# Re-interleaving the last channel group's rounding, converting and transposing with the first three FFN tiles, on GpSimd, ScalarE and TensorE

A Trainium2 kernel in raw Bass, reviewed for correctness before it was run.

## The reference

~~~python
import numpy as np
import jax
import jax.numpy as jnp
def _softmax(x, axis=-1):
    return jax.nn.softmax(x, axis=axis)
def _gelu(x):
    return jax.nn.gelu(x, approximate=True)
def _silu(x):
    return jax.nn.silu(x)
def _sigmoid(x):
    return jax.nn.sigmoid(x)
def _layernorm(x, axis=-1, eps=1e-05):
    m = jnp.mean(x, axis=axis, keepdims=True)
    v = jnp.var(x, axis=axis, keepdims=True)
    return (x - m) / jnp.sqrt(v + eps)
def _scatter_add(tgt, idx, src, axis=0):
    return tgt.at[idx].add(src)
def _segment_sum(src, seg, n):
    return jax.ops.segment_sum(src, seg, n)
kernel_name = 'mk_adaln_ffn_d1_seqx_r8_f404a4'
def setup_inputs(seed: int=0):
    np.random.seed(seed)
    _w = jnp.asarray
    def _rec_inputs():
        import jax
        import jax.numpy as jnp
        _rk = jax.random.key(seed)
        x = -0.000125 + 0.9999 * jax.random.normal(jax.random.fold_in(_rk, 1), (128, 32, 512), jnp.float32)
        _lenS = 32 - jax.random.randint(jax.random.fold_in(_rk, 7), (128,), 0, max(1, 32 // 4) + 1, jnp.int32)
        _lenS2 = 32 - jax.random.randint(jax.random.fold_in(_rk, 8), (128,), 0, max(1, 32 // 4) + 1, jnp.int32)
        cond_128 = 0.0061147 + 1.02565 * jax.random.normal(jax.random.fold_in(_rk, 11), (128, 128), jnp.float32)
        fside_S_0 = -0.022604 + 0.987366 * jax.random.normal(jax.random.fold_in(_rk, 12), (32,), jnp.float32)
        return (x, cond_128, fside_S_0)
    x, cond_128, fside_S_0 = _rec_inputs()
    def _L0_cond_setup():
        import jax, jax.numpy as jnp
        import numpy as np
        from jax import lax
        N, C_IN, L = (32, 32, 512)
        C_OUT, K, GROUPS = (32, 9, 4)
        C_DIM, PAD, STRIDE = (128, 4, 1)
        key = jax.random.key(seed)
        k1, k2, k3, k4, k5 = jax.random.split(key, 5)
        x = jax.random.normal(k1, (N, C_IN, L), dtype=jnp.float32)
        c = jax.random.normal(k2, (N, C_DIM), dtype=jnp.float32)
        weight = jax.random.normal(k3, (C_OUT, C_IN // GROUPS, K), dtype=jnp.float32)
        c_weight = jax.random.normal(k4, (C_OUT, C_DIM), dtype=jnp.float32)
        bias = jax.random.normal(k5, (C_OUT,), dtype=jnp.float32)
        return {'x': x, 'c': c, 'weight': weight, 'c_weight': c_weight, 'bias': bias}
    _L0_cond_all = _L0_cond_setup()
    _L0_cond_in = {k: v for k, v in _L0_cond_all.items() if k in ('weight', 'c_weight')}
    del _L0_cond_all
    def _L0_ffn_setup():
        import jax, jax.numpy as jnp
        import numpy as np
        HIDDEN = 512
        INTER = 1376
        B, S = (2, 256)
        QMAX = 127.0
        def fake_quant(t, axis):
            s = jnp.max(jnp.abs(t), axis=axis, keepdims=True) / QMAX
            s = jnp.maximum(s, 1e-08)
            q = jnp.clip(jnp.round(t / s), -QMAX - 1.0, QMAX) * s
            return t + jax.lax.stop_gradient(q - t)
        def qlinear(x, w):
            xq = fake_quant(x, axis=-1)
            wq = fake_quant(w, axis=1)
            return jnp.einsum('bsh,oh->bso', xq, wq)
        key = jax.random.key(seed)
        k0, k1, k2, k3 = jax.random.split(key, 4)
        x = jax.random.normal(k0, (B, S, HIDDEN), dtype=jnp.float32)
        sc_h = 1.0 / np.sqrt(HIDDEN)
        sc_i = 1.0 / np.sqrt(INTER)
        w_gate = jax.random.normal(k1, (INTER, HIDDEN), dtype=jnp.float32) * sc_h
        w_up = jax.random.normal(k2, (INTER, HIDDEN), dtype=jnp.float32) * sc_h
        w_down = jax.random.normal(k3, (HIDDEN, INTER), dtype=jnp.float32) * sc_i
        return {'x': x, 'w_gate': w_gate, 'w_up': w_up, 'w_down': w_down}
    _L0_ffn_all = _L0_ffn_setup()
    _L0_ffn_in = {k: v for k, v in _L0_ffn_all.items() if k in ('w_gate', 'w_up', 'w_down')}
    del _L0_ffn_all
    return {'x': x, 'cond_128': cond_128, 'fside_S_0': fside_S_0, 'L0_cond_weight': _L0_cond_in['weight'], 'L0_cond_c_weight': _L0_cond_in['c_weight'], 'L0_ffn_w_gate': _L0_ffn_in['w_gate'], 'L0_ffn_w_up': _L0_ffn_in['w_up'], 'L0_ffn_w_down': _L0_ffn_in['w_down']}
def reference(x, cond_128, fside_S_0, L0_cond_weight, L0_cond_c_weight, L0_ffn_w_gate, L0_ffn_w_up, L0_ffn_w_down):
    import jax
    import jax.numpy as jnp
    def _L0_cond_ref(x, c, weight, c_weight, bias):
        import jax, jax.numpy as jnp
        import numpy as np
        from jax import lax
        N, C_IN, L = (32, 32, 512)
        C_OUT, K, GROUPS = (32, 9, 4)
        C_DIM, PAD, STRIDE = (128, 4, 1)
        out = lax.conv_general_dilated(x, weight, window_strides=(STRIDE,), padding=[(PAD, PAD)], dimension_numbers=('NCH', 'OIH', 'NCH'), feature_group_count=GROUPS)
        ctx = jnp.einsum('nd,od->no', c, c_weight)
        out = out + ctx[:, :, None] + bias[None, :, None]
        return out
    def _L0_ffn_ref(x, w_gate, w_up, w_down):
        import jax, jax.numpy as jnp
        import numpy as np
        HIDDEN = 512
        INTER = 1376
        B, S = (2, 256)
        QMAX = 127.0
        def fake_quant(t, axis):
            s = jnp.max(jnp.abs(t), axis=axis, keepdims=True) / QMAX
            s = jnp.maximum(s, 1e-08)
            q = jnp.clip(jnp.round(t / s), -QMAX - 1.0, QMAX) * s
            return t + jax.lax.stop_gradient(q - t)
        def qlinear(x, w):
            xq = fake_quant(x, axis=-1)
            wq = fake_quant(w, axis=1)
            return jnp.einsum('bsh,oh->bso', xq, wq)
        gate = qlinear(x, w_gate)
        up = qlinear(x, w_up)
        h = jax.nn.silu(gate) * up
        return qlinear(h, w_down)
    x = x + _L0_ffn_ref(_L0_cond_ref(x, cond_128, L0_cond_weight, L0_cond_c_weight, fside_S_0), L0_ffn_w_gate, L0_ffn_w_up, L0_ffn_w_down)
    return x
_drawn_inputs = setup_inputs
def setup_inputs(seed=0):
    import zlib
    import numpy as np
    out = dict(_drawn_inputs(seed))
    spreads = {}
    factors = {}
    for name, (base, spread) in spreads.items():
        noise = np.random.default_rng([zlib.crc32(name.encode()), seed]).standard_normal(out[name].shape)
        drawn = base * np.exp(spread * noise) if base else spread * noise
        out[name] = jnp.asarray(drawn.astype(out[name].dtype))
    for name, factor in factors.items():
        out[name] = (out[name] * factor).astype(out[name].dtype)
    return out
~~~

## The kernel before

This version deadlocked:

~~~text
DeadlockException: Deadlock detected!
simulate(): machine quiescent with 52 timeline(s) still parked — deadlock:
  core 0 I-1545: parked on SemWait { wait: SyncWait { sync_type: semaphore, id: 146, ant_name: Some("silu_scaled"), wait_mode: sem_ge_imm, wait_value: Some(1), wait_reg: None }, receive_overhead_ns: 7 }
  core 0 I-1548: parked on DeviceAcquire { device: Engine { engine: DVE, component: WAIT_STAGE }, role: OTHER, parts: DeviceParts { mask: 65535, mode: 0 } }
  core 0 I-3041: parked on DeviceAcquire { device: Engine { engine: PE, component: WAIT_STAGE }, role: OTHER, parts: DeviceParts { mask: 65535, mode: 0 } }
  core 0 I-3041: parked on SemWait { wait: SyncWait { sync_type: semaphore, id: 147, ant_name: Some("h_ready"), wait_mode: sem_ge_imm, wait_value: Some(1), wait_reg: None }, receive_overhead_ns: 29 }
  core 0 I-3042: parked on DeviceAcquire { device: Engine { engine: PE, component: WAIT_STAGE }, role: OTHER, parts: DeviceParts { mask: 65535, mode: 0 } }
  core 0 I-3043: parked on DeviceAcquire { device: Engine { engine: PE, component: WAIT_STAGE }, role: OTHER, parts: DeviceParts { mask: 65535, mode: 0 } }
  core 0 I-3044: parked on DeviceAcquire { device: Engine { engine: PE, component: WAIT_STAGE }, role: OTHER, parts: DeviceParts { mask: 65535, mode: 0 } }
  core 0 I-3046: parked on DeviceAcquire { device: Engine { engine: PE, component: WAIT_STAGE }, role: OTHER, parts: DeviceParts { mask: 65535, mode: 0 } }
[cut]
~~~

~~~python
from contextlib import ExitStack
import concourse.bass as bass
from concourse import mybir
ALU = mybir.AluOpType
ACT = mybir.ActivationFunctionType
F32 = mybir.dt.float32
BF16 = mybir.dt.bfloat16
AX_X = mybir.AxisListType.X
P = 128
QMAX = 127.0
SMALLEST_SCALE = 1e-8
MAGIC = 12582912.0
PAD = 4
def adaln_ffn(nc, x, x_blocks, cond_ctx_bias, taps_wide, w_gate_up, w_down, out):
    N, C, L = x.shape
    BLOCK = 4 * PAD
    CI = P // BLOCK
    GROUPS = C // CI
    INTER = w_gate_up.shape[0]
    assert N == P and CI == 8 and L == 512
    KT = L // P
    JT = -(-INTER // P)
    TAIL = INTER - (JT - 1) * P
    REACH = BLOCK + 2 * PAD
    BLOCKS = x_blocks.shape[2]
    SPAN = 512 // CI
    SPANS = L // SPAN
    PER_SPAN = SPAN // BLOCK
    LEAST = 16
    LEFT = LEAST - 2 * PAD
    WIDTH = LEFT + REACH
    SLOTS = GROUPS * SPANS
    assert BLOCKS == L // BLOCK + 1 and taps_wide.shape == (CI, C * WIDTH + BLOCK - 1)
    TPG = CI * P
    TILES = C
    PIECES = ((0, 512), (512, 512), (1024, INTER - 1024))
    NP = len(PIECES)
    H_BUFS, SG_BUFS, HQ_BUFS, HQT_BUFS, XO_BUFS = 3, 2, 2, 4, 4
    LAG = 3
    with ExitStack() as ctx:
        def sb(name, shape, dt=F32):
            return ctx.enter_context(nc.sbuf_tensor(name, shape, dt))
        def sem(name):
            return ctx.enter_context(nc.semaphore(name))
        xq_t = sb("xq_t", [P, KT, C * N], BF16)
        wgu_t = sb("wgu_t", [P, 2, KT, INTER], BF16)
        wd_t = sb("wd_t", [P, JT, L], BF16)
        wd_scale_row = sb("wd_scale_row", [P, L])
        gu_scale_row = sb("gu_scale_row", [P, 2, INTER])
        sg_mem = sb("sg_mem", [P, SG_BUFS * INTER])
        slab0 = sb("slab0", [P, BLOCKS * N])
        slab1 = sb("slab1", [P, BLOCKS * N])
        y_mem = sb("y_mem", [P, 2 * CI * L])
        w_mem = sb("w_mem", [P, KT * INTER])
        xo_mem = sb("xo_mem", [P, XO_BUFS * L])
        toeplitz = sb("toeplitz", [P, GROUPS, CI, WIDTH])
        ident = sb("ident", [P, P])
        ident_bf = sb("ident_bf", [P, P], BF16)
        small_sb = sb("small_sb", [P, N + 2 * C])
        silu_trial = sb("silu_trial", [P, 1])
        shift = sb("shift", [P, C])
        gu_max = sb("gu_max", [P, JT, 2])
        gu_scale = sb("gu_scale", [P, JT, 2])
        gu_inv = sb("gu_inv", [P, JT, 2])
        d_max = sb("d_max", [P, KT])
        d_scale = sb("d_scale", [P, KT])
        d_inv = sb("d_inv", [P, KT])
        y_part = sb("y_part", [P, 2, CI, SPANS // 2])
        y_max = sb("y_max", [P, 2, CI])
        x_scale = sb("x_scale", [P, C])
        x_inv = sb("x_inv", [P, C])
        h_max = sb("h_max", [P, C])
        h_scale = sb("h_scale", [P, C])
        h_inv = sb("h_inv", [P, C])
        slabs = [slab0[:, :].rearrange("p (b n) -> p b n", n=N), slab1[:, :].rearrange("p (b n) -> p b n", n=N)]
        y = [y_mem[:, b * CI * L:(b + 1) * CI * L].rearrange("p (c l) -> p c l", c=CI) for b in range(2)]
        w_in = w_mem[:, 0:4 * 2 * L].rearrange("p (s m l) -> p s m l", s=4, m=2)
        wd_in = [w_mem[:, INTER * i:INTER * (i + 1)] for i in (3, 0, 1, 2)]
        assert 3 * INTER >= 4 * 2 * L
        wq = sg_mem[:, 0:2 * L].bitcast(BF16).rearrange("p (s m l) -> p s m l", s=2, m=2)
        wdq = sg_mem[:, :].bitcast(BF16)[:, 0:INTER]
        yq = xo_mem[:, :].bitcast(BF16).rearrange("p (c l) -> p c l", c=CI)
        HQ_WORDS = JT * P // 2
        assert H_BUFS * INTER <= BLOCKS * N and (HQ_BUFS + HQT_BUFS) * HQ_WORDS + 2 * L <= KT * INTER
        h = [slab0[:, b * INTER:(b + 1) * INTER] for b in range(H_BUFS)]
        sg = [sg_mem[:, b * INTER:(b + 1) * INTER] for b in range(SG_BUFS)]
        hq = [w_mem[:, b * HQ_WORDS:(b + 1) * HQ_WORDS].bitcast(BF16) for b in range(HQ_BUFS)]
        hq_t = [w_mem[:, b * HQ_WORDS:(b + 1) * HQ_WORDS].bitcast(BF16).rearrange("p (j n) -> p j n", n=P)
                for b in range(HQ_BUFS, HQ_BUFS + HQT_BUFS)]
        down_out = w_mem[:, KT * INTER - 2 * L:KT * INTER].rearrange("p (b l) -> p b l", b=2)
        xo = xo_mem[:, :].rearrange("p (c l) -> p c l", c=XO_BUFS)
        banks = [ctx.enter_context(nc.psum_tensor(f"bank{i}", [P, 512], F32)) for i in range(8)]
        conv_bank = banks[0:4]
        w_bank, xq_bank = banks[4:6], banks[6:8]
        gate_bank, up_bank, down_bank = banks[0:3], banks[3:6], banks[6:8]
        def halves(bank):
            return bank[:, :].bitcast(BF16)
        small_in = sem("small_in")
        taps_in = sem("taps_in")
        first_blocks_in = sem("first_blocks_in")
        slab_in = [[sem(f"slab_in{b}_half{n}") for n in range(2)] for b in range(2)]
        w_tile_in = [sem(f"w_tile_in{s}") for s in range(4)]
        wd_tile_in = [sem(f"wd_tile_in{o}") for o in range(KT)]
        ident_step = sem("ident_step")
        ctx_done = sem("ctx_done")
        shift_ready = sem("shift_ready")
        conv_done = sem("conv_done")
        y_ready = sem("y_ready")
        y_part_ready = sem("y_part_ready")
        y_max_ready = sem("y_max_ready")
        x_scale_ready = sem("x_scale_ready")
        x_inv_ready = sem("x_inv_ready")
        y_rounded = sem("y_rounded")
        yq_ready = sem("yq_ready")
        xq_turned = sem("xq_turned")
        xq_copied = sem("xq_copied")
        gu_max_ready = sem("gu_max_ready")
        gu_scale_ready = sem("gu_scale_ready")
        gu_inv_ready = sem("gu_inv_ready")
        gate_rounded = sem("gate_rounded")
        up_rounded = sem("up_rounded")
        wq_ready = sem("wq_ready")
        w_turned = sem("w_turned")
        w_copied = sem("w_copied")
        d_max_ready = sem("d_max_ready")
        d_scale_ready = sem("d_scale_ready")
        d_inv_ready = sem("d_inv_ready")
        d_rounded = sem("d_rounded")
        wdq_ready = sem("wdq_ready")
        pad_zero = sem("pad_zero")
        gate_done = sem("gate_done")
        up_done = sem("up_done")
        gate_scaled = sem("gate_scaled")
        silu_done = sem("silu_done")
        silu_scaled = sem("silu_scaled")
        h_ready = sem("h_ready")
        h_max_ready = sem("h_max_ready")
        h_scale_ready = sem("h_scale_ready")
        h_inv_ready = sem("h_inv_ready")
        h_rounded = sem("h_rounded")
        hq_ready = sem("hq_ready")
        hq_turned = [sem(f"hq_turned{b}") for b in range(HQT_BUFS)]
        down_done = sem("down_done")
        down_scaled = sem("down_scaled")
        out_ready = sem("out_ready")
        residual_in = [sem(f"residual_in{t}") for t in range(XO_BUFS)]
        stored = [sem(f"stored{t}") for t in range(XO_BUFS)]
        GATE_UP_SLOTS = [0, 2, 3, 5, 6, 8, 9, 11, 12, 14, 16]
        DOWN_SLOTS = [20, 22, 24, 26]
        ROUND, CONVERT, TURN, COPY = 1, 2, 4, 5
        def weights_at(slots, q, lag):
            return slots.index(q - lag) if q - lag in slots else None
        ROUND_SLOTS = [[SPANS * (g + 1) + 3 * c // 4 for c in range(CI)] for g in range(GROUPS)]
        def channels_at(q, lag):
            return [(g, c) for g in range(GROUPS) for c in range(CI) if ROUND_SLOTS[g][c] + lag == q]
        ROW_PARTS = ((0, 4), (4, 8), (8, JT))
        XQ_USES = [(at, "scales of w_gate_up", part, m)
                   for part, slots in enumerate(((6, 7), (12, 15), (18, 19))) for m, at in enumerate(slots)]
        for g in range(GROUPS):
            first = SPANS * (g + 1)
            if g == GROUPS - 1:
                XQ_USES += [(first + 4, "scales of w_down", g, 0)]
            XQ_USES += [(first + at, "tokens", g, p) for p, at in enumerate((5, 6, 8, 9))]
        XQ_USES.sort(key=lambda use: use[0])
        def turned_uses(g, p):
            return [use[1:] for use in XQ_USES].index(("tokens", g, p)) + 1
        def row_uses(p):
            return max(n + 1 for n, use in enumerate(XQ_USES) if use[1] == "scales of w_gate_up" and use[2] == p)
        def xq_uses_at(q, lag):
            return [n for n, use in enumerate(XQ_USES) if use[0] + lag == q]
        assert not xq_uses_at(SLOTS - 1, 0)
        W_USES = JT + 2 * KT
        def rows(j):
            return P if j < JT - 1 else TAIL
        block = ctx.enter_context(nc.Block())
        @block.sync
        def _(sp):
            def load_slab(g, n):
                if g >= 2 and not n:
                    sp.wait_ge(conv_done, SPANS * (g - 1))
                half = BLOCKS // 2 + 1
                blocks = slice(half, BLOCKS) if n else slice(0, half)
                sp.dma_start(slabs[g % 2][:, blocks, :], x_blocks[g, :, blocks, :]).then_inc(slab_in[g % 2][n], 16)
            def load_w(j):
                if j >= 4:
                    sp.wait_ge(wq_ready, j - 3)
                r = rows(j)
                sp.dma_start(w_in[0:r, j % 4, :, :], w_gate_up[P * j:P * j + r, :, :]).then_inc(w_tile_in[j % 4], 16)
            def load_w_down(o):
                sp.dma_start(wd_in[o], w_down[P * o:P * (o + 1), :]).then_inc(wd_tile_in[o], 16)
            first = PER_SPAN * 2 + 1
            sp.dma_start(slabs[0][:, 0:first, :], x_blocks[0, :, 0:first, :]).then_inc(first_blocks_in, 16)
            sp.dma_start(slabs[0][:, first:BLOCKS // 2 + 1, :], x_blocks[0, :, first:BLOCKS // 2 + 1, :])\
                .then_inc(slab_in[0][0], 16)
            load_w(0)
            load_w(1)
            load_slab(0, 1)
            load_w(2)
            load_w(3)
            load_w(4)
            load_slab(1, 0)
            load_w(5)
            load_w(6)
            load_slab(1, 1)
            load_w(7)
            load_slab(2, 0)
            load_w(8)
            load_slab(2, 1)
            load_w(9)
            load_w(10)
            load_w_down(0)
            load_slab(3, 0)
            sp.wait_ge(wq_ready, JT)
            load_w_down(1)
            load_w_down(2)
            load_slab(3, 1)
            load_w_down(3)
            def load_residual(i):
                sp.dma_start(xo[:, i % XO_BUFS, :], x[:, i, :]).then_inc(residual_in[i % XO_BUFS], 16)
            def turn_hq(i):
                sp.wait_ge(hq_ready, i + 1)
                if i >= HQT_BUFS:
                    sp.wait_ge(down_done, i - HQT_BUFS + 1)
                sp.dma_start_transpose(hq_t[i % HQT_BUFS], hq[i % HQ_BUFS]).then_inc(hq_turned[i % HQT_BUFS], 16)
            def store(i):
                sp.wait_ge(out_ready, i + 1)
                sp.dma_start(out[:, i, :], xo[:, i % XO_BUFS, :]).then_inc(stored[i % XO_BUFS], 16)
            sp.wait_ge(xq_turned, len(XQ_USES))
            for i in range(XO_BUFS):
                load_residual(i)
            sp.wait_ge(pad_zero, HQ_BUFS)
            for i in range(1, TILES + 1):
                turn_hq(i - 1)
                if i >= LAG + 1:
                    store(i - LAG - 1)
                if i > XO_BUFS:
                    sp.wait_ge(stored[(i - 1) % XO_BUFS], 16 * ((i - 1) // XO_BUFS))
                    load_residual(i - 1)
            for i in range(TILES - LAG, TILES):
                store(i)
            for b in range(XO_BUFS):
                sp.wait_ge(stored[b], 16 * (TILES // XO_BUFS))
        @block.gpsimd
        def _(pool):
            pool.memset(ident[:, :], 0.0).then_inc(ident_step, 1)
            pool.memset(ident_bf[:, :], 0.0).then_inc(ident_step, 1)
            pool.wait_ge(ident_step, 2)
            for m in (ident, ident_bf):
                pool.affine_select(out=m[:, :], in_=m[:, :], compare_op=ALU.not_equal, fill=1.0, base=0,
                                   pattern=[[-1, P]], channel_multiplier=1).then_inc(ident_step, 1)
            def round_gate(j):
                r = rows(j)
                pool.wait_ge(gu_inv_ready, j + 1)
                wj = w_in[0:r, j % 4, 0, :]
                pool.tensor_scalar(wj, wj, gu_inv[0:r, j, 0:1], MAGIC, ALU.mult, ALU.add).then_inc(gate_rounded, 1)
            def convert_gate_up(j):
                r = rows(j)
                pool.wait_ge(gate_rounded, j + 1)
                pool.wait_ge(up_rounded, j + 1)
                if j >= 2:
                    pool.wait_ge(w_turned, j - 1)
                pool.tensor_scalar(wq[0:r, j % 2, :, :], w_in[0:r, j % 4, :, :], -MAGIC, 1.0, ALU.add,
                                   ALU.mult).then_inc(wq_ready, 1)
            def round_down(o):
                pool.wait_ge(d_inv_ready, o + 1)
                pool.tensor_scalar(wd_in[o], wd_in[o], d_inv[:, o:o + 1], MAGIC, ALU.mult, ALU.add)\
                    .then_inc(d_rounded, 1)
            def convert_down(o):
                pool.wait_ge(d_rounded, o + 1)
                pool.wait_ge(w_turned, JT + 2 * o)
                pool.tensor_scalar(wdq, wd_in[o], -MAGIC, 1.0, ALU.add, ALU.mult).then_inc(wdq_ready, 1)
            def convert_y(g, c):
                n = CI * g + c
                pool.wait_ge(y_rounded, n + 1)
                if g:
                    pool.wait_ge(xq_turned, turned_uses(g - 1, c // 2))
                pool.tensor_scalar(yq[:, c, :], y[g % 2][:, c, :], -MAGIC, 1.0, ALU.add, ALU.mult)\
                    .then_inc(yq_ready, 1)
            def zero_pad(b):
                pool.wait_ge(wdq_ready, KT)
                pool.memset(hq[b][:, INTER:JT * P], 0.0).then_inc(pad_zero, 1)
            for q in range(SLOTS + SPANS):
                for g, c in channels_at(q, 1):
                    convert_y(g, c)
                j = weights_at(GATE_UP_SLOTS, q, CONVERT)
                if j is not None:
                    convert_gate_up(j)
                j = weights_at(GATE_UP_SLOTS, q, ROUND)
                if j is not None:
                    round_gate(j)
                o = weights_at(DOWN_SLOTS, q, CONVERT)
                if o is not None:
                    convert_down(o)
                o = weights_at(DOWN_SLOTS, q, ROUND)
                if o is not None:
                    round_down(o)
            for b in range(HQ_BUFS):
                zero_pad(b)
            def scale_silu(i, p):
                at, n = PIECES[p]
                s = sg[i % SG_BUFS][:, at:at + n]
                if i == 0:
                    pool.wait_ge(xq_copied, row_uses(p))
                pool.wait_ge(silu_done, NP * i + p + 1)
                pool.tensor_tensor(s, s, gu_scale_row[:, 1, at:at + n], ALU.mult).then_inc(silu_scaled, 1)
            def add_residual(i):
                t = i % XO_BUFS
                pool.wait_ge(residual_in[t], 16 * (i // XO_BUFS + 1))
                pool.wait_ge(down_scaled, i + 1)
                pool.tensor_tensor(xo[:, t, :], xo[:, t, :], down_out[:, i % 2, :], ALU.add).then_inc(out_ready, 1)
            for i in range(TILES):
                scale_silu(i, 0)
                if i >= LAG + 1:
                    add_residual(i - LAG - 1)
                scale_silu(i, 1)
                scale_silu(i, 2)
            for i in range(TILES - LAG - 1, TILES):
                add_residual(i)
        @block.scalar
        def _(act):
            act.dma_start(small_sb[:, :], cond_ctx_bias).then_inc(small_in, 16)
            act.dma_start(toeplitz[:, :, :, :].rearrange("p g c o -> p (g c o)"),
                          bass.AP(taps_wide.tensor, 0, [[taps_wide.shape[1], CI], [1, BLOCK], [1, C * WIDTH]]))\
                .then_inc(taps_in, 16)
            act.wait_ge(small_in, 16)
            act.activation(silu_trial[:, :], small_sb[:, 0:1], ACT.Silu)
            def round_up(j):
                r = rows(j)
                act.wait_ge(gu_inv_ready, j + 1)
                wj = w_in[0:r, j % 4, 1, :]
                act.activation(wj, wj, ACT.Copy, bias=MAGIC, scale=gu_inv[0:r, j, 1:2]).then_inc(up_rounded, 1)
            def round_y(g, c):
                yc = y[g % 2][:, c, :]
                act.wait_ge(x_inv_ready, g + 1)
                act.activation(yc, yc, ACT.Copy, bias=MAGIC, scale=x_inv[:, CI * g + c:CI * g + c + 1])\
                    .then_inc(y_rounded, 1)
            def copy_gate_up(j):
                r = rows(j)
                act.wait_ge(w_turned, j + 1)
                src = halves(w_bank[j % 2]).rearrange("p (m k r) -> p m k r", m=2, k=KT)
                act.activation(wgu_t[:, :, :, P * j:P * j + r].rearrange("p m k r -> p (m k) r"),
                               src[:, :, :, 0:r].rearrange("p m k r -> p (m k) r"), ACT.Copy).then_inc(w_copied, 1)
            def copy_down(o):
                cols = slice(P * o, P * (o + 1))
                n = JT + 2 * o
                act.wait_ge(w_turned, n + 1)
                act.activation(wd_t[:, 0:8, cols],
                               halves(w_bank[n % 2]).rearrange("p (j r) -> p j r", j=8), ACT.Copy).then_inc(w_copied, 1)
                act.wait_ge(w_turned, n + 2)
                rest = halves(w_bank[(n + 1) % 2]).rearrange("p (j r) -> p j r", j=8)
                act.activation(wd_t[:, 8:JT - 1, cols], rest[:, 0:JT - 9, :], ACT.Copy)
                act.activation(wd_t[0:TAIL, JT - 1, cols], rest[0:TAIL, JT - 9, :], ACT.Copy).then_inc(w_copied, 1)
            def copy_xq(n):
                _, kind, g, p = XQ_USES[n]
                act.wait_ge(xq_turned, n + 1)
                bank = xq_bank[n % 2]
                if kind == "scales of w_gate_up":
                    first, last = P * ROW_PARTS[g][0], min(P * ROW_PARTS[g][1], INTER)
                    act.activation(gu_scale_row[:, p, first:last], bank[:, 0:last - first], ACT.Copy).then_inc(xq_copied, 1)
                elif kind == "scales of w_down":
                    act.activation(wd_scale_row[:, :], bank[:, :], ACT.Copy).then_inc(xq_copied, 1)
                else:
                    at = TPG * g + 2 * P * p
                    act.activation(xq_t[:, :, at:at + 2 * P], halves(bank).rearrange("p (k t) -> p k t", k=KT),
                                   ACT.Copy).then_inc(xq_copied, 1)
            for q in range(SLOTS):
                for n in xq_uses_at(q, 1):
                    copy_xq(n)
                j = weights_at(GATE_UP_SLOTS, q, COPY)
                if j is not None:
                    copy_gate_up(j)
                o = weights_at(DOWN_SLOTS, q, COPY)
                if o is not None:
                    copy_down(o)
                for g, c in channels_at(q, 0):
                    round_y(g, c)
                j = weights_at(GATE_UP_SLOTS, q, ROUND)
                if j is not None:
                    round_up(j)
            def silu(i, p):
                at, n = PIECES[p]
                s = sg[i % SG_BUFS][:, at:at + n]
                act.wait_ge(gate_scaled, NP * i + p + 1)
                act.activation(s, s, ACT.Silu, scale=x_scale[:, i:i + 1]).then_inc(silu_done, 1)
            def round_h(i):
                hi = h[i % H_BUFS]
                act.wait_ge(h_inv_ready, i + 1)
                act.activation(hi, hi, ACT.Copy, bias=MAGIC, scale=h_inv[:, i:i + 1]).then_inc(h_rounded, 1)
            def convert_h(i):
                act.wait_ge(h_rounded, i + 1)
                if i == 0:
                    act.wait_ge(wdq_ready, KT)
                if i >= HQ_BUFS:
                    act.wait_ge(hq_turned[(i - HQ_BUFS) % HQT_BUFS], 16 * ((i - HQ_BUFS) // HQT_BUFS + 1))
                act.activation(hq[i % HQ_BUFS][:, 0:INTER], h[i % H_BUFS], ACT.Copy, bias=-MAGIC).then_inc(hq_ready, 1)
            for i in range(TILES):
                for q in range(SLOTS + 3 * i, SLOTS + 3 * i + 3):
                    for g, c in channels_at(q, 0):
                        round_y(g, c)
                    for n in xq_uses_at(q, 0):
                        copy_xq(n)
                silu(i, 0)
                silu(i, 1)
                if i:
                    round_h(i - 1)
                silu(i, 2)
                if i:
                    convert_h(i - 1)
            round_h(TILES - 1)
            convert_h(TILES - 1)
        @block.vector
        def _(dve):
            def scale_of(top, scale, top_ready, scale_ready, n):
                dve.wait_ge(top_ready, n)
                dve.tensor_scalar(scale, top, 1.0 / QMAX, SMALLEST_SCALE, ALU.mult, ALU.max).then_inc(scale_ready, 1)
            def inverse_of(scale, inv, scale_ready, inv_ready, n):
                dve.wait_ge(scale_ready, n)
                dve.reciprocal(inv, scale).then_inc(inv_ready, 1)
            def weights(q, step):
                if q in GATE_UP_SLOTS:
                    j = GATE_UP_SLOTS.index(q)
                    r = rows(j)
                    if step == 0:
                        dve.wait_ge(w_tile_in[j % 4], 16 * (j // 4 + 1))
                        dve.tensor_reduce(gu_max[0:r, j, :], w_in[0:r, j % 4, :, :], AX_X, ALU.max,
                                          apply_absolute_value=True).then_inc(gu_max_ready, 1)
                    elif step == 1:
                        scale_of(gu_max[0:r, j, :], gu_scale[0:r, j, :], gu_max_ready, gu_scale_ready, j + 1)
                    else:
                        inverse_of(gu_scale[0:r, j, :], gu_inv[0:r, j, :], gu_scale_ready, gu_inv_ready, j + 1)
                elif q in DOWN_SLOTS:
                    o = DOWN_SLOTS.index(q)
                    if step == 0:
                        dve.wait_ge(wd_tile_in[o], 16)
                        dve.tensor_reduce(d_max[:, o:o + 1], wd_in[o], AX_X, ALU.max,
                                          apply_absolute_value=True).then_inc(d_max_ready, 1)
                    elif step == 1:
                        scale_of(d_max[:, o:o + 1], d_scale[:, o:o + 1], d_max_ready, d_scale_ready, o + 1)
                    else:
                        inverse_of(d_scale[:, o:o + 1], d_inv[:, o:o + 1], d_scale_ready, d_inv_ready, o + 1)
            def add_shift(q):
                g, i = divmod(q, SPANS)
                if i == 0 and g >= 2:
                    dve.wait_ge(yq_ready, CI * (g - 1))
                dve.wait_ge(conv_done, q + 1)
                dve.tensor_tensor(y[g % 2][:, :, SPAN * i:SPAN * (i + 1)],
                                  conv_bank[q % 4][:, :].rearrange("p (c l) -> p c l", c=CI),
                                  shift[:, CI * g:CI * (g + 1)].unsqueeze(2).broadcast_to([P, CI, SPAN]),
                                  ALU.add).then_inc(y_ready, 1)
            def fold_y(q):
                g, i = divmod(q, SPANS)
                dve.wait_ge(y_ready, q + 1)
                dve.tensor_reduce(y_part[:, g % 2, :, i // 2:i // 2 + 1], y[g % 2][:, :, SPAN * (i - 1):SPAN * (i + 1)],
                                  AX_X, ALU.max, apply_absolute_value=True).then_inc(y_part_ready, 1)
            def group_scales(g):
                cols = slice(CI * g, CI * (g + 1))
                dve.wait_ge(y_part_ready, SPANS // 2 * (g + 1))
                dve.tensor_reduce(y_max[:, g % 2, :], y_part[:, g % 2, :, :], AX_X, ALU.max).then_inc(y_max_ready, 1)
                scale_of(y_max[:, g % 2, :], x_scale[:, cols], y_max_ready, x_scale_ready, g + 1)
                inverse_of(x_scale[:, cols], x_inv[:, cols], x_scale_ready, x_inv_ready, g + 1)
            for q in range(SLOTS):
                if q == 0:
                    dve.wait_ge(small_in, 16)
                    dve.wait_ge(ctx_done, 1)
                    dve.tensor_tensor(shift[:, :], xq_bank[0][:, 0:C], small_sb[:, N + C:N + 2 * C],
                                      ALU.add).then_inc(shift_ready, 1)
                    dve.wait_ge(shift_ready, 1)
                    add_shift(q)
                    for step in range(3):
                        weights(q, step)
                    continue
                weights(q, 0)
                add_shift(q)
                weights(q, 1)
                if q % SPANS == SPANS - 1:
                    fold_y(q)
                elif q % 2 == 0 and q % SPANS:
                    fold_y(q - 1)
                weights(q, 2)
                if q % SPANS == SPANS - 1:
                    group_scales(q // SPANS)
            def scale_gate(i, p):
                at, n = PIECES[p]
                if i == 0:
                    dve.wait_ge(w_turned, W_USES)
                    dve.wait_ge(xq_copied, row_uses(p))
                if i >= SG_BUFS:
                    dve.wait_ge(h_ready, NP * (i - SG_BUFS) + p + 1)
                dve.wait_ge(gate_done, NP * i + p + 1)
                dve.tensor_tensor(sg[i % SG_BUFS][:, at:at + n], gate_bank[p][:, 0:n], gu_scale_row[:, 0, at:at + n],
                                  ALU.mult).then_inc(gate_scaled, 1)
            def multiply_up(i, p):
                at, n = PIECES[p]
                if i >= H_BUFS:
                    dve.wait_ge(hq_ready, i - H_BUFS + 1)
                dve.wait_ge(up_done, NP * i + p + 1)
                dve.wait_ge(silu_scaled, NP * i + p + 1)
                dve.scalar_tensor_tensor(h[i % H_BUFS][:, at:at + n], up_bank[p][:, 0:n], x_scale[:, i:i + 1],
                                         sg[i % SG_BUFS][:, at:at + n], ALU.mult, ALU.mult).then_inc(h_ready, 1)
            def token_scales(i):
                one = slice(i, i + 1)
                dve.wait_ge(h_ready, NP * (i + 1))
                dve.tensor_reduce(h_max[:, one], h[i % H_BUFS], AX_X, ALU.max, apply_absolute_value=True)\
                    .then_inc(h_max_ready, 1)
                scale_of(h_max[:, one], h_scale[:, one], h_max_ready, h_scale_ready, i + 1)
                inverse_of(h_scale[:, one], h_inv[:, one], h_scale_ready, h_inv_ready, i + 1)
            def scale_down(i):
                if i >= 2:
                    dve.wait_ge(out_ready, i - 1)
                dve.wait_ge(down_done, i + 1)
                dve.scalar_tensor_tensor(down_out[:, i % 2, :], down_bank[i % 2][:, :], h_scale[:, i:i + 1],
                                         wd_scale_row[:, :], ALU.mult, ALU.mult).then_inc(down_scaled, 1)
            for i in range(TILES):
                scale_gate(i, 0)
                if i:
                    multiply_up(i - 1, 2)
                if i >= LAG + 1:
                    scale_down(i - LAG - 1)
                scale_gate(i, 1)
                if i:
                    token_scales(i - 1)
                multiply_up(i, 0)
                scale_gate(i, 2)
                multiply_up(i, 1)
            multiply_up(TILES - 1, 2)
            token_scales(TILES - 1)
            for i in range(TILES - LAG - 1, TILES):
                scale_down(i)
        @block.tensor
        def _(pe):
            def conv_span(q):
                g, i = divmod(q, SPANS)
                if q == 0:
                    pe.wait_ge(first_blocks_in, 16)
                if q == 2 or (i == 0 and g):
                    pe.wait_ge(slab_in[g % 2][0], 16 * (g // 2 + 1))
                if i == SPANS // 2:
                    pe.wait_ge(slab_in[g % 2][1], 16 * (g // 2 + 1))
                if q >= 4:
                    pe.wait_ge(y_ready, q - 3)
                out_span = conv_bank[q % 4][:, :].rearrange("p (c l) -> p c l", c=CI)
                for b in range(PER_SPAN + 1):
                    first = BLOCK * b - 2 * PAD
                    lo, hi = max(first, 0), min(first + REACH, SPAN)
                    lo = min(lo, SPAN - LEAST)
                    tap = LEFT + lo - first
                    last = pe.matmul(out_span[:, :, lo:hi], slabs[g % 2][:, PER_SPAN * i + b, :],
                                     toeplitz[:, g, :, tap:tap + hi - lo],
                                     start=(b == 0), stop=(b == PER_SPAN), skip_group_check=True)
                last.then_inc(conv_done, 1)
            def turn_gate_up(j):
                r = rows(j)
                pe.wait_ge(wq_ready, j + 1)
                if j >= 2:
                    pe.wait_ge(w_copied, j - 1)
                dst = halves(w_bank[j % 2]).rearrange("p (m k r) -> p m k r", m=2, k=KT)
                for m in range(2):
                    for k in range(KT):
                        last = pe.transpose(dst[:, m, k, 0:r], wq[0:r, j % 2, m, P * k:P * (k + 1)],
                                            ident_bf[0:r, 0:r])
                last.then_inc(w_turned, 1)
            def turn_down(o):
                pe.wait_ge(wdq_ready, o + 1)
                for half, js in enumerate((range(0, 8), range(8, JT))):
                    n = JT + 2 * o + half
                    pe.wait_ge(w_copied, n - 1)
                    dst = halves(w_bank[n % 2]).rearrange("p (j r) -> p j r", j=8)
                    for j in js:
                        r = rows(j)
                        last = pe.transpose(dst[0:r, j - js[0], :], wdq[:, P * j:P * j + r], ident_bf[:, :])
                    last.then_inc(w_turned, 1)
            def spread(bank, column, n):
                for t in range(n):
                    last = pe.transpose(bank[:, P * t:P * (t + 1)], column(t).broadcast_to([P, P]), ident[:, :])
                return last
            def turn_xq(n):
                _, kind, g, p = XQ_USES[n]
                if n >= 2:
                    pe.wait_ge(xq_copied, n - 1)
                bank = xq_bank[n % 2]
                if kind == "scales of w_gate_up":
                    first, last = ROW_PARTS[g]
                    pe.wait_ge(gu_scale_ready, last)
                    for j in range(first, last):
                        r = rows(j)
                        turned = pe.transpose(bank[:, P * (j - first):P * (j - first) + r],
                                              gu_scale[0:r, j, p:p + 1].broadcast_to([r, P]), ident[0:r, 0:r])
                    turned.then_inc(xq_turned, 1)
                elif kind == "scales of w_down":
                    pe.wait_ge(d_scale_ready, KT)
                    spread(bank, lambda t: d_scale[:, t:t + 1], KT).then_inc(xq_turned, 1)
                else:
                    pe.wait_ge(yq_ready, CI * g + 2 * p + 2)
                    dst = halves(bank).rearrange("p (k c n) -> p k c n", k=KT, c=2)
                    for k in range(KT):
                        for c in range(2):
                            last = pe.transpose(dst[:, k, c, :], yq[:, 2 * p + c, P * k:P * (k + 1)], ident_bf[:, :])
                    last.then_inc(xq_turned, 1)
            pe.wait_ge(small_in, 16)
            pe.matmul(xq_bank[0][:, 0:C], small_sb[:, 0:N], small_sb[:, N:N + C], start=True, stop=True)\
                .then_inc(ctx_done, 1)
            pe.wait_ge(taps_in, 16)
            for q in range(SLOTS):
                conv_span(q)
                if q == 0:
                    pe.wait_ge(ident_step, 4)
                if q == SPANS:
                    pe.wait_ge(shift_ready, 1)
                j = weights_at(GATE_UP_SLOTS, q, TURN)
                if j is not None:
                    turn_gate_up(j)
                o = weights_at(DOWN_SLOTS, q, TURN)
                if o is not None:
                    turn_down(o)
                for n in xq_uses_at(q, 0):
                    turn_xq(n)
            def gate_up(i):
                for p, (at, n) in enumerate(PIECES):
                    for m, (bank, done, free) in enumerate(((gate_bank, gate_done, gate_scaled),
                                                            (up_bank, up_done, h_ready))):
                        if i:
                            pe.wait_ge(free, NP * (i - 1) + p + 1)
                        elif m and not p:
                            pe.wait_ge(y_ready, SLOTS)
                        elif m:
                            pe.wait_ge(w_copied, W_USES)
                        for k in range(KT):
                            last = pe.matmul(bank[p][:, 0:n], xq_t[:, k, P * i:P * (i + 1)], wgu_t[:, m, k, at:at + n],
                                             start=(k == 0), stop=(k == KT - 1))
                        last.then_inc(done, 1)
            def down(i):
                pe.wait_ge(hq_turned[i % HQT_BUFS], 16 * (i // HQT_BUFS + 1))
                if i < 2:
                    pe.wait_ge(xq_copied, len(XQ_USES))
                else:
                    pe.wait_ge(down_scaled, i - 1)
                for j in range(JT):
                    r = rows(j)
                    last = pe.matmul(down_bank[i % 2][:, :], hq_t[i % HQT_BUFS][0:r, j, :], wd_t[0:r, j, :],
                                     start=(j == 0), stop=(j == JT - 1))
                last.then_inc(down_done, 1)
            pe.wait_ge(w_copied, JT)
            pe.wait_ge(xq_copied, max(turned_uses(0, p) for p in range(CI // 2)))
            pe.wait_ge(y_ready, SLOTS - 1)
            for i in range(TILES):
                if i % CI == 0:
                    pe.wait_ge(xq_copied, max(turned_uses(i // CI, p) for p in range(CI // 2)))
                gate_up(i)
                if i >= LAG:
                    down(i - LAG)
                for q in range(SLOTS + 3 * i, SLOTS + 3 * i + 3):
                    for n in xq_uses_at(q, 0):
                        turn_xq(n)
            for i in range(TILES - LAG, TILES):
                down(i)
def kernel(x, cond_128, fside_S_0, L0_cond_weight, L0_cond_c_weight, L0_ffn_w_gate, L0_ffn_w_up, L0_ffn_w_down):
    import numpy as np
    import concourse.bacc as bacc
    from concourse.bass_utils import run_bass_kernel_spmd
    n, c, length = np.shape(x)
    ci = np.shape(L0_cond_weight)[1]
    step = 128 // ci
    blocks = length // step + 1
    x_wide = np.zeros((n, c, blocks * step), np.asarray(x).dtype)
    x_wide[:, :, PAD:PAD + length] = x
    x_blocks = np.ascontiguousarray(x_wide.reshape(n, c // ci, ci, blocks, step)[..., ::-1].transpose(1, 2, 4, 3, 0)
                                    .reshape(c // ci, ci * step, blocks, n))
    taps = np.asarray(L0_cond_weight).transpose(1, 0, 2)[:, :, ::-1]
    spaced = np.zeros((ci, c, 2 * step), taps.dtype)
    spaced[:, :, 2 * PAD:2 * PAD + taps.shape[2]] = taps
    taps_wide = np.zeros((ci, c * 2 * step + step - 1), taps.dtype)
    taps_wide[:, step - 1:] = spaced.reshape(ci, -1)
    arrays = {
        "x": np.ascontiguousarray(x),
        "x_blocks": x_blocks,
        "cond_ctx_bias": np.concatenate((np.asarray(cond_128).T, np.asarray(L0_cond_c_weight).T,
                                         np.broadcast_to(np.asarray(fside_S_0), (128, c))), axis=1),
        "taps_wide": taps_wide,
        "w_gate_up": np.stack((np.asarray(L0_ffn_w_gate), np.asarray(L0_ffn_w_up)), axis=1),
        "w_down": np.ascontiguousarray(L0_ffn_w_down),
    }
    nc = bacc.Bacc("TRN2", target_bir_lowering=False, num_devices=1)
    args = [nc.dram_tensor(n, a.shape, mybir.dt.from_np(a.dtype), kind="ExternalInput").ap() for n, a in arrays.items()]
    out = nc.dram_tensor("out", arrays["x"].shape, F32, kind="ExternalOutput").ap()
    adaln_ffn(nc, *args, out)
    r = run_bass_kernel_spmd(nc, [arrays], core_ids=[0])
    return r.results[0]["out"]
~~~

## The change

The kernel runs a grouped conv with a conditioning shift, int8-style fake quantisation, a gate/up/down FFN and a residual. It is written in raw Bass with hand-placed semaphores. The work left over from the last conv group (rounding `y`, converting it to bf16, turning it into `xq_t`, and spreading the `w_down` scales) is now dealt out four slots per tile over tiles 0 to 2 by `slots_in_tile`. GpSimd no longer finishes that work before its first `scale_silu`. ScalarE rounds between the first two silu pieces and copies the turned banks at the end of the tile, so the first FFN tiles overlap the end of the quantisation.

~~~diff
--- before.py
+++ after.py
@@ -169,8 +169,10 @@
         def xq_uses_at(q, lag):
             return [n for n, use in enumerate(XQ_USES) if use[0] + lag == q]
         assert not xq_uses_at(SLOTS - 1, 0)
         W_USES = JT + 2 * KT
+        def slots_in_tile(i):
+            return range(SLOTS + 4 * i, SLOTS + 4 * i + 4) if i < 3 else ()
         def rows(j):
             return P if j < JT - 1 else TAIL
         block = ctx.enter_context(nc.Block())
         @block.sync
@@ -278,9 +280,9 @@
                     .then_inc(yq_ready, 1)
             def zero_pad(b):
                 pool.wait_ge(wdq_ready, KT)
                 pool.memset(hq[b][:, INTER:JT * P], 0.0).then_inc(pad_zero, 1)
-            for q in range(SLOTS + SPANS):
+            for q in range(SLOTS):
                 for g, c in channels_at(q, 1):
                     convert_y(g, c)
                 j = weights_at(GATE_UP_SLOTS, q, CONVERT)
                 if j is not None:
@@ -312,8 +314,11 @@
                 scale_silu(i, 0)
                 if i >= LAG + 1:
                     add_residual(i - LAG - 1)
                 scale_silu(i, 1)
+                for q in slots_in_tile(i):
+                    for g, c in channels_at(q, 1):
+                        convert_y(g, c)
                 scale_silu(i, 2)
             for i in range(TILES - LAG - 1, TILES):
                 add_residual(i)
         @block.scalar
@@ -393,20 +398,21 @@
                 if i >= HQ_BUFS:
                     act.wait_ge(hq_turned[(i - HQ_BUFS) % HQT_BUFS], 16 * ((i - HQ_BUFS) // HQT_BUFS + 1))
                 act.activation(hq[i % HQ_BUFS][:, 0:INTER], h[i % H_BUFS], ACT.Copy, bias=-MAGIC).then_inc(hq_ready, 1)
             for i in range(TILES):
-                for q in range(SLOTS + 3 * i, SLOTS + 3 * i + 3):
+                silu(i, 0)
+                for q in slots_in_tile(i):
                     for g, c in channels_at(q, 0):
                         round_y(g, c)
-                    for n in xq_uses_at(q, 0):
-                        copy_xq(n)
-                silu(i, 0)
                 silu(i, 1)
                 if i:
                     round_h(i - 1)
                 silu(i, 2)
                 if i:
                     convert_h(i - 1)
+                for q in slots_in_tile(i):
+                    for n in xq_uses_at(q, 0):
+                        copy_xq(n)
             round_h(TILES - 1)
             convert_h(TILES - 1)
         @block.vector
         def _(dve):
@@ -647,9 +653,9 @@
                     pe.wait_ge(xq_copied, max(turned_uses(i // CI, p) for p in range(CI // 2)))
                 gate_up(i)
                 if i >= LAG:
                     down(i - LAG)
-                for q in range(SLOTS + 3 * i, SLOTS + 3 * i + 3):
+                for q in slots_in_tile(i):
                     for n in xq_uses_at(q, 0):
                         turn_xq(n)
             for i in range(TILES - LAG, TILES):
                 down(i)
~~~

## The check

The check is the build for the chip, then a run in the instruction-level simulator with its race detector on. The run must end, and the outputs must be finite and agree with the reference within bounds. The ways it can end:

A. it passes
B. a data race: two accesses to the same memory (SBUF, PSUM or DRAM) that nothing orders, a PSUM bank conflict among them
C. a semaphore race: a wait that different increments can meet, or an increment or clear that is not ordered with a wait and can change what the wait sees
D. deadlock or hang: instructions wait on each other for ever, whether the build finds the cycle, the simulator stops, or the run times out
E. NaN or inf turns up in an output or on the way
F. wrong values: finite, but they differ from the reference by more than the check allows
G. a read of memory that was never written or still holds another tile's data, or an access out of bounds
H. the build refuses the kernel: no space, an operand or instruction that the hardware rules do not allow, or a check of the builder such as low-precision accumulation
I. the chip stops the program with an error

## The review, before the run

The main risk is a wait cycle among the five in-order streams in tiles 0 to 2, so that comes first.

**Slots.** `ROUND_SLOTS[3]` is 32,32,33,34,35,35,36,37. `slots_in_tile` gives 32–35, 36–39 and 40–43.
- ScalarE rounds c=0..5 in tile 0 and c=6,7 in tile 1.
- GpSimd (lag 1) converts c=0..3 in tile 0 and c=4..7 in tile 1.
- `XQ_USES` has 23 entries. Slots up to 30 are n=0..15; the main loops turn and copy them all, n=15 being copied at q=31.
- Tile 0 takes n=16,17, tile 1 takes 18,19,20 and tile 2 takes 21,22. TensorE and ScalarE agree.
- Cutting GpSimd's loop to `range(SLOTS)` loses nothing else. Its last weight step is 26+2=28, and group 2 converts by q=30.

**Tile 0.**
- TensorE's `gate_up(0)` needs only main-loop results. `turn_xq(16)` and `turn_xq(17)` need `xq_copied` 15 and 16 and `yq_ready` 22 and 24, all from the main loops.
- GpSimd's `scale_silu(0, 0)` now comes before any group-3 convert, so `silu_scaled` reaches 1 and `h_ready` follows.
- `convert_y(3, 0..3)` needs `y_rounded` 25–28 (ScalarE, after `silu(0, 0)`) and `xq_turned` 15 and 16 (main loop).
- ScalarE's copies of 16 and 17 need `xq_turned` 17 and 18, raised after `gate_up(0)`.

**Tile 1.**
- VectorE's `scale_gate(1, 0)` needs `gate_done` 4, which follows the turns above. `multiply_up(0, 2)` then needs `silu_scaled` 3, which tile 0 supplies.
- `convert_y(3, 4..7)` needs `xq_turned` 17 and 18 (TensorE, tile 0).
- `turn_xq(18)`, `(19)` and `(20)` need `xq_copied` 17, 18 and 19 and, for the tokens, `yq_ready` 26 and 28. Count 19 comes from copy 18 at the end of ScalarE's tile 1. That copy waits on `silu(1, 2)` and `convert_h(0)`, neither of which needs `gate_up(2)`. No cycle.

**Tile 2.** `turn_xq(21)` and `(22)` need `xq_copied` 20 and 21 and `yq_ready` 30 and 32, all produced in tile 1. `down(0)` in tile 3 needs `xq_copied` 23, from the end of ScalarE's tile 2. The sync engine's `sp.wait_ge(xq_turned, len(XQ_USES))` is met in tile 2, before `convert_h(2)` needs `hq_turned[0]`.

**Steady state.** `scale_down(i-4)` follows `down(i-4)` from TensorE's tile i-1. `add_residual(i-4)` follows it in GpSimd's tile i. `load_residual(k)` waits for the store of k-4. The tails cover tiles 28–31 of `scale_down` and `add_residual`, `down` 29–31 and eight stores per buffer.

**Reused memory.**
- `yq` is rewritten after `turned_uses(g - 1, c // 2)`. The residual loads over it wait for all 23 turns.
- `sg` lies over `wq`/`wdq`; `w_turned` 19 guards it (11 + 2·4).
- `h` lies over `slab0`; `up_done` orders it after the conv reads, and `hq_ready` guards reuse.
- `hq`, `hq_t` and `down_out` lie over `w_mem`; `wdq_ready` 4 comes before all of them. 6·704+1024=5248 words fit in 5504.
- `hq` reuse waits `hq_turned`. `hq_t` reuse waits `down_done`.

**PSUM.** Banks 0–2 wait `y_ready` 31, bank 3 waits 32, and banks 4–5 wait `w_copied` 19. Banks 6–7 pass to `down_bank` at `xq_copied` 23, and each turn waits for the copy two uses earlier. The conv's single `start` per span fits the Trainium skill's PSUM page: later blocks overwrite columns whose bits are clear and add to the rest.

**Semaphores.** Each compute semaphore has one incrementing engine. DMA semaphores are per buffer, and a second increment is only issued after the earlier wait has been passed. VectorE waits on its own `h_scale_ready` and `x_scale_ready`, as the VectorE page requires for a same-engine read after write.

**Uninitialised reads.** The pads of both `hq` buffers are zeroed and awaited through `pad_zero`. The tail uses rows `0:96`.

**Numerics.** Integers up to 127 are exact in bf16, and the magic-number rounding is to nearest even. Reciprocal-multiply can flip a rare tie, which is a small error.

**Least trusted.** The `dma_start_transpose` into a `p j n` view and the down/store half of the loop. The earlier run stopped in tile 0, so they were built but never shown to run.

A 86%, B 4%, C 2%, D 3%, E 1%, F 2%, G 1%, H 0.5%, I 0.5%.

Forecast: A.

## The result

The version passed the check.

## Why

The version before shows which cycle had to be broken first.

**Code order, version before.**
- GpSimd ran `for q in range(SLOTS + SPANS):`, slots 0 to 39, so all eight `convert_y(3, c)` stood ahead of `scale_silu(0, 0)`.
- ScalarE's tile 0 covered slots 32 to 34. It rounded c=0..3, then came `silu(0, 0)`, `silu(0, 1)` and `silu(0, 2)`. The round of c=4 (slot 35) stood in tile 1.
- VectorE had `scale_gate(0, 0)`, `scale_gate(0, 1)`, `multiply_up(0, 0)`, `scale_gate(0, 2)`.

**Who waited for whom.** `convert_y(3, 4)` needs `y_rounded` 29, which ScalarE raises only after `silu(0, 2)`. That needs `gate_scaled` 3 from `scale_gate(0, 2)`, behind `multiply_up(0, 0)`, which needs `silu_scaled` 1. GpSimd raises that in `scale_silu(0, 0)`, behind the convert.

The report fits. `silu_scaled` at value 1 is awaited only in `multiply_up(0, 0)`. TensorE's `h_ready` at value 1 is the first up piece of `gate_up(1)`, a victim outside the cycle. Lines for GpSimd and ScalarE are not among those printed, so their places come from the code.

**Version after.** `for q in range(SLOTS):` ends GpSimd's early loop, and `scale_silu(0, 0)` now precedes every group-3 convert. `silu_scaled` 1 therefore waits on `silu(0, 0)` and on work of the main loops. Tile 0 converts c=0..3 from rounds ScalarE issues after `silu(0, 0)`. Tile 1 converts c=4..7; c=4,5 were rounded in tile 0, and c=6,7 after `silu(1, 0)`.

**Bank turns.** `pe.wait_ge(xq_copied, n - 1)` makes `turn_xq(20)` in tile 1 wait for copy 18, at the end of ScalarE's tile 1. Everything ahead of that copy needs `gate_up(1)` at most, which TensorE has already issued. `turn_xq(21)` and `turn_xq(22)` need copies 19 and 20 and `yq_ready` 30 and 32, all from tile 1.

**Reused memory.** `pool.wait_ge(xq_turned, turned_uses(g - 1, c // 2))` keeps a convert from overwriting `yq` before group 2 is turned. `sp.wait_ge(xq_turned, len(XQ_USES))` keeps residual loads off `yq`. `pe.wait_ge(xq_copied, len(XQ_USES))` keeps `down` off banks 6 and 7 until all 23 copies are done.

**Small slips (deduced from the code, not run).**
- Keeping `range(SLOTS + SPANS)` beside the new ScalarE order would close the cycle again at c=6, whose round stands in tile 1.
- `i < 2` in `slots_in_tile` would cover slots 32 to 39 only. Uses 21 and 22, at slots 40 and 41, would never be turned, `xq_turned` would stop at 21, and the sync engine would wait for ever.
- Dropping the `turned_uses` wait alone would not let a convert overwrite `yq` under a transpose here: ScalarE's `copy_xq` has waited for the same turn before it raises the `y_rounded` or `silu_done` count that GpSimd waits for.

**Not settled.** No run has only part of the edit, so it is not shown whether moving ScalarE's copies to the end of the tile was needed. By the code, moving GpSimd's converts behind `scale_silu(0, 0)` is what cuts the cycle traced above. By the code, four slots instead of three were needed too: with three, use 22 at slot 41 stands in TensorE's tile 3 behind `down(0)`, which waits for `xq_copied` 23. The version before thus held a second deadlock that its run, stopped earlier, did not reach. The margin of the numeric agreement is not shown.

## On a chip

The Trainium skill's ScalarE page says the engine evaluates fitted cubics with a per-function error budget, and a small error can tip a rounding in the later quantisation. Timing of the moved work on a chip, and so whether the overlap gains anything, rests on nothing shown.

## The review in hindsight

The review was right, and the deciding step was its walk through tiles 0 to 2 with counted semaphore values. The key line is "GpSimd's `scale_silu(0, 0)` now comes before any group-3 convert, so `silu_scaled` reaches 1 and `h_ready` follows." It then cleared the tightest new dependency, `turn_xq(20)` on copy 18, by showing that nothing ahead of that copy needs `gate_up(2)`.

One real gap is that it never wrote out the old cycle. It checked the new order forward without showing which edge of the printed deadlock had gone. Following `silu_scaled` 1 back through `convert_y(3, 4)` and `y_rounded` 29 would have tied the edit to the report.

Its remark that the earlier run stopped in tile 0 is loose: VectorE was there, but TensorE's wait on `h_ready` 1 counts out to `gate_up(1)`. The forecast did not depend on this.

## What to carry to other kernels

When work is moved between in-order engine streams, list each engine's instructions in code order around the move and follow every wait back to its increment, checking that no increment stands behind an instruction that needs the waiter. An early loop that drains leftover work on one engine deadlocks if another engine produces part of that work only after a step that depends, directly or through a third engine, on the first engine's later results. Also count that the new slot ranges cover every use, and that the last use stands ahead of any wait for the full total in its own stream.
